# A change to a kernel

A Trainium2 kernel in raw Bass. Each change is traced through the code before it is run; then its result is given, and at the end why.

## The inputs

From the reference program:

~~~python
kernel_name = 'mk_sandwich_d2_jaxref_r8_6951f2'
~~~

The reference program's inputs, by name, type and shape:

~~~text
L0_attn_x: float32 [16, 512, 128]
L0_attn_A: float32 [128]
L0_attn_B: float32 [128, 128]
L0_attn_W: float32 [128, 128]
L0_attn_b: float32 [128]
L0_ffn_n1_w: float32 [128]
L0_ffn_n2_w: float32 [128]
L0_ffn_wq: float32 [128, 128]
L0_ffn_wk: float32 [128, 128]
L0_ffn_wv: float32 [128, 128]
L0_ffn_wo: float32 [128, 128]
L0_ffn_qn_w: float32 [8]
L0_ffn_kn_w: float32 [8]
L0_ffn_gate_w: float32 [4, 128]
L0_ffn_e0_up: float32 [256, 128]
L0_ffn_e0_down: float32 [128, 256]
L0_ffn_e1_w1: float32 [256, 128]
L0_ffn_e1_w2: float32 [256, 128]
L0_ffn_e1_down: float32 [128, 256]
L0_ffn_e2_l1: float32 [256, 128]
L0_ffn_e2_l2: float32 [256, 256]
L0_ffn_e2_l3: float32 [256, 256]
L0_ffn_e2_l4: float32 [128, 256]
L0_ffn_e3_down: float32 [128, 128]
L0_ffn_e3_up: float32 [256, 128]
L0_ffn_e3_out: float32 [128, 256]
L1_attn_Wa_w: float32 [32, 128]
L1_attn_Wa_b: float32 [32]
L1_attn_log_gamma: float32 []
L1_attn_WB_w: float32 [32, 128]
L1_attn_WB_b: float32 [32]
L1_attn_WC_w: float32 [128, 32]
L1_attn_WC_b: float32 [128]
L1_attn_D_skip: float32 [128]
L1_attn_ln_w: float32 [128]
L1_attn_ln_b: float32 [128]
L1_ffn_w_gate: int32 [384, 128]
L1_ffn_w_up: int32 [384, 128]
L1_ffn_w_down: int32 [128, 384]
~~~

## The kernel

This version passes the check below. Parts that the changes do not touch are left out, as marked.

~~~python
import math
from contextlib import ExitStack
import numpy as np
import concourse.bass as bass
from concourse import mybir
F32 = mybir.dt.float32
BF16 = mybir.dt.bfloat16
I32 = mybir.dt.int32
ALU = mybir.AluOpType
ACT = mybir.ActivationFunctionType
AX = mybir.AxisListType
P = 128
B, T, D = 16, 512, 128
NT = T // P
TILES = B * NT
LN_EPS = 1e-5
RMS_EPS = 1.1920929e-07
HEADS, HD = 16, 8
# ... lines 19 to 22 left out
STATE = 32
FREQS = STATE // 2
SLOTS = 6
# ... lines 26 to 35 left out
def constant_table():
# ... lines 37 to 41 left out
    row = np.arange(P)
    same = (row[:, None] // 64 == row[None, :] // 64) & (row[:, None] % PAIRS == row[None, :] % PAIRS)
    put("headmean", same / HD)
    n, f = np.arange(STATE)[:, None], np.arange(FREQS)[None, :]
    turn = 2 * np.pi * ((n * f) % STATE) / STATE
    alt = (-1.0) ** np.arange(STATE)
    re, im = np.cos(turn), -np.sin(turn)
    twice = np.where(f == 0, 1.0, 2.0) / STATE
    dre, dim = np.zeros((P, 2, P)), np.zeros((P, 2, P))
    ire, iim = np.zeros((P, 2, P)), np.zeros((P, 2, P))
    dny, iny = np.zeros((P, 2, 8)), np.zeros((8, 2, P))
    for half in range(2):
        for j in range(4):
            rows, cols = slice(STATE * j, STATE * (j + 1)), slice(FREQS * (4 * half + j), FREQS * (4 * half + j + 1))
            dre[rows, half, cols], dim[rows, half, cols] = re, im
            ire[cols, half, rows], iim[cols, half, rows] = (re * twice).T, (im * twice).T
            dny[rows, half, 4 * half + j] = alt
            iny[4 * half + j, half, rows] = alt / STATE
    put("dft_re", dre.reshape(P, -1)), put("dft_im", dim.reshape(P, -1)), put("dft_ny", dny.reshape(P, -1))
    put("inv_re", ire.reshape(P, -1)), put("inv_im", iim.reshape(P, -1)), put("inv_ny", iny.reshape(8, -1))
# ... lines 62 to 80 stand in the diff
    return max(n, 0) if isinstance(n, int) else n
def in_twos(eng, first, second):
    first(0, 0)
    with eng.Fori(0, B // 2 - 1) as i:
        first(i, 1)
        second(i, 0)
        first(i + 1, 0)
        second(i, 1)
    last = B // 2 - 1
    first(last, 1)
    second(last, 0)
    second(last, 1)
def tiles(buf, b):
    return buf[:, bass.ds(b * NT, NT), :]
def per_tile(stat):
    return stat.unsqueeze(2).to_broadcast([P, NT, D])
def layer_stats(nc, dve, src, stats, moments):
    for t in range(NT):
        nc.vector.bn_stats(stats[:, t, :], src[:, t, :])
    dve.drain()
    for t in range(NT):
        nc.vector.bn_aggr(moments[:, t, :], stats[:, t, :])
    dve.drain()
def build(nc, io):
    with ExitStack() as whole:
        def sb(name, shape, dt=F32, ctx=whole):
            return ctx.enter_context(nc.sbuf_tensor(name, shape, dt))
        X = sb("X", [P, TILES, D])
        XL = sb("XL", [P, TILES, D])
        const = sb("const", [P, NCONST])
        ident = const[:, COLS["ident"][0]:COLS["ident"][1]]
        minus_half = sb("minus_half", [P, 16])
        bank = [whole.enter_context(nc.psum_tensor(f"bank{n}", [P, 512], F32)) for n in range(8)]
# ... lines 114 to 116 left out
        for phase in PHASES:
            with ExitStack() as ctx:
                phase(ctx=ctx, sb=lambda name, shape, dt=F32, ctx=ctx: sb(name, shape, dt, ctx),
                      sem=lambda name, ctx=ctx: ctx.enter_context(nc.semaphore(name)), **common)
def const_part(const, name, rows=P):
    return const[0:rows, COLS[name][0]:COLS[name][1]]
def bcast_rows(ap, n=P):
    return ap.rearrange("(a n) -> a n", a=1).to_broadcast([n, ap.shape[0]])
def column(ap):
    return ap.rearrange("(n a) -> n a", a=1)
def first_layer(nc, io, X, XL, const, ident, minus_half, bank, ctx, sb, sem, scratch):
    BT, WT = sb("s1_BT", [P, P]), sb("s1_WT", [P, P])
    Acol, Arow = sb("s1_A", [P, 1]), sb("s1_Abc", [P, T])
    bias, ones = sb("s1_bias", [1, NT * D]), sb("s1_ones", [1, P])
    stats, moments = sb("s1_stats", [P, NT, 6]), sb("s1_moments", [P, 2, 2, NT, 2])
    ve, rstd = sb("s1_ve", [P, 2, 2, NT]), sb("s1_rstd", [P, 2, 2, NT])
    xl, z = sb("s1_xl", [P, 2, NT, D]), sb("s1_z", [P, 2, NT, D])
    stats2 = sb("s1_stats2", [P, NT, 6])
    xT, h = sb("s1_xT", [P, 2, T]), sb("s1_h", [P, 2, T])
    loaded, x_in = sem("s1_loaded"), [sem(f"s1_x{n}") for n in range(4)]
    filled = sem("s1_filled")
    var1, rstd1, var2, rstd2 = sem("s1_var1"), sem("s1_rstd1"), sem("s1_var2"), sem("s1_rstd2")
    xl_ready, turned, xT_ready, u_ready = sem("s1_xl_ready"), sem("s1_turned"), sem("s1_xT_ready"), sem("s1_u_ready")
    h_ready, y_ready, z_ready, added = sem("s1_h_ready"), sem("s1_y_ready"), sem("s1_z_ready"), sem("s1_added")
    xT_bank, u_bank, y_bank = bank[0:2], bank[2:4], bank[4:6]
    x_dram = io["x"].rearrange("b (t p) f -> p (b t) f", p=P)
    PIECE, LOADS = TILES // 4, 8 * 16
    STAGES, PEELED = 5, 6
    with nc.Block() as block:
        @block.sync
        def _(sp):
            sp.dma_start(const[:, :], io["consts"][:, :]).then_inc(loaded, 16)
            for n in range(4):
                sp.dma_start(X[:, n * PIECE:(n + 1) * PIECE, :], x_dram[:, n * PIECE:(n + 1) * PIECE, :]).then_inc(x_in[n], 16)
                if n == 0:
                    sp.dma_start(BT[:, :], io["BT"][:, :]).then_inc(loaded, 16)
                    sp.dma_start(WT[:, :], io["WT"][:, :]).then_inc(loaded, 16)
                    sp.dma_start(Acol[:, :], column(io["A"])).then_inc(loaded, 16)
                    for t in range(NT):
                        sp.dma_start(bias[:, t * D:(t + 1) * D], io["b"].rearrange("(a f) -> a f", a=1)).then_inc(loaded, 16)
        @block.vector
        def _(dve):
            nc.vector.memset(ones[:, :], 1.0)
            nc.vector.memset(minus_half[:, :], -0.5).then_inc(filled, 1)
            dve.wait_ge(loaded, LOADS)
            nc.vector.tensor_copy(Arow[:, :], Acol[:, :].to_broadcast([P, T]))
            def x_stats(i, p):
                b = 2 * i + p
                if isinstance(b, int):
                    dve.wait_ge(x_in[b * NT // PIECE], 16)
                    if b == PEELED - 1:
                        for n in range(4):
                            dve.wait_ge(x_in[n], 16)
                layer_stats(nc, dve, tiles(X, b), stats, moments[:, p, 0, :, :])
                nc.vector.tensor_scalar(ve[:, p, 0, :], moments[:, p, 0, :, 1], LN_EPS, None, ALU.add).then_inc(var1, 1)
                dve.drain()
            def normalise(i, p):
                b = 2 * i + p
                dve.wait_ge(rstd1, b + 1)
                dve.wait_ge(turned, counted(b - 1))
                for t in range(NT):
                    last = nc.vector.tensor_scalar(xl[:, p, t, :], X[:, b * NT + t, :], moments[:, p, 0, t, 0:1],
                                                   rstd[:, p, 0, t:t + 1], ALU.subtract, ALU.mult)
                last.then_inc(xl_ready, 1)
                dve.drain()
            def scan(i, p):
                b = 2 * i + p
                dve.wait_ge(u_ready, b + 1)
                dve.wait_ge(y_ready, counted(b - 1))
                nc.vector.tensor_tensor_scan(h[:, p, :], Arow[:, :], u_bank[p][:, :], 0.0, ALU.mult, ALU.add).then_inc(h_ready, 1)
            def y_stats(i, p):
                b = 2 * i + p
                dve.wait_ge(y_ready, b + 1)
                layer_stats(nc, dve, y_bank[p][:, :].rearrange("p (t f) -> p t f", t=NT), stats2, moments[:, p, 1, :, :])
                nc.vector.tensor_scalar(ve[:, p, 1, :], moments[:, p, 1, :, 1], LN_EPS, None, ALU.add).then_inc(var2, 1)
                dve.drain()
            def normalise_y(i, p):
                b = 2 * i + p
                dve.wait_ge(rstd2, b + 1)
                dve.wait_ge(added, counted(b - 1))
                for t in range(NT):
                    last = nc.vector.tensor_scalar(z[:, p, t, :], y_bank[p][:, t * P:(t + 1) * P], moments[:, p, 1, t, 0:1],
                                                   rstd[:, p, 1, t:t + 1], ALU.subtract, ALU.mult)
                last.then_inc(z_ready, 1)
                dve.drain()
            pipeline(dve, STAGES, (4, normalise_y), (0, x_stats), (1, normalise), (3, y_stats), (2, scan))
        @block.gpsimd
        def _(pool):
            pool.wait_ge(filled, 1)
            def invert_x(i, p):
                pool.wait_ge(var1, 2 * i + p + 1)
                nc.gpsimd.tensor_tensor(rstd[:, p, 0, :], ve[:, p, 0, :], minus_half[:, 0:NT], ALU.pow).then_inc(rstd1, 1)
            def invert_y(i, p):
                pool.wait_ge(var2, 2 * i + p + 1)
                nc.gpsimd.tensor_tensor(rstd[:, p, 1, :], ve[:, p, 1, :], minus_half[:, 0:NT], ALU.pow).then_inc(rstd2, 1)
            def add(i, p):
                b = 2 * i + p
                pool.wait_ge(z_ready, b + 1)
                nc.gpsimd.tensor_tensor(tiles(X, b), tiles(X, b), z[:, p, :, :], ALU.add).then_inc(added, 1)
            pipeline(pool, STAGES, (4, add), (0, invert_x), (3, invert_y))
        @block.scalar
        def _(act):
            def copy_xT(i, p):
                b = 2 * i + p
                act.wait_ge(turned, b + 1)
                act.wait_ge(u_ready, counted(b - 1))
                nc.scalar.activation(xT[:, p, :], xT_bank[p][:, :], ACT.Copy).then_inc(xT_ready, 1)
            pipeline(act, STAGES, (1, copy_xT))
        @block.tensor
        def _(pe):
            pe.wait_ge(loaded, LOADS)
            pe.wait_ge(filled, 1)
            def turn(i, p):
                b = 2 * i + p
                pe.wait_ge(xl_ready, b + 1)
                pe.wait_ge(xT_ready, counted(b - 1))
                for t in range(NT):
                    last = nc.tensor.transpose(xT_bank[p][:, t * P:(t + 1) * P], xl[:, p, t, :], ident)
                last.then_inc(turned, 1)
            def project(i, p):
                b = 2 * i + p
                pe.wait_ge(xT_ready, b + 1)
                pe.wait_ge(h_ready, counted(b - 1))
                nc.tensor.matmul(u_bank[p][:, :], BT[:, :], xT[:, p, :], start=True, stop=True).then_inc(u_ready, 1)
            def output(i, p):
                b = 2 * i + p
                pe.wait_ge(h_ready, b + 1)
                pe.wait_ge(z_ready, counted(b - 1))
# ... lines 245 to 248 left out
                last.then_inc(y_ready, 1)
            pipeline(pe, STAGES, (3, output), (2, project), (1, turn))
ROWS = SLOTS * HD * 2
SHIFTED = ROWS + 6
def qkv_layer(nc, io, X, XL, const, ident, minus_half, bank, ctx, sb, sem, scratch):
    STAGES = 6
    Wq, Wk, Wv = sb("q_Wq", [P, D]), sb("q_Wk", [P, D]), sb("q_Wv", [P, D])
    cols = sb("q_cols", [P, 4])
    stats, moments = sb("q_stats", [P, NT, 6]), sb("q_moments", [P, 2, NT, 2])
    ve, rstd = sb("q_ve", [P, 2, 2, NT]), sb("q_rstd", [P, 2, 2, NT])
    h, hT = sb("q_h", [P, 2, NT, D]), sb("q_hT", [P, 2, T])
# ... lines 260 to 262 left out
    loaded, filled = sem("q_loaded"), sem("q_filled")
    var1, rstd1, h_ready, turned, hT_ready = sem("q_var"), sem("q_rstd"), sem("q_h_ready"), sem("q_turned"), sem("q_hT_ready")
# ... lines 265 to 271 left out
    with nc.Block() as block:
# ... lines 273 to 292 left out
        def _(dve):
# ... lines 294 to 296 left out
            def x_stats(i, p):
                layer_stats(nc, dve, tiles(X, 2 * i + p), stats, moments[:, p, :, :])
                nc.vector.tensor_scalar(ve[:, p, 0, :], moments[:, p, :, 1], LN_EPS, None, ALU.add)
                nc.vector.tensor_scalar(ve[:, p, 1, :], moments[:, p, :, 1], 1.0 + RMS_EPS, LN_EPS * RMS_EPS, ALU.mult,
                                        ALU.add).then_inc(var1, 1)
                dve.drain()
            def normalise(i, p):
                b = 2 * i + p
                dve.wait_ge(rstd1, b + 1)
                dve.wait_ge(turned, counted(b - 1))
                for t in range(NT):
                    nc.vector.tensor_scalar(XL[:, b * NT + t, :], X[:, b * NT + t, :], moments[:, p, t, 0:1], rstd[:, p, 0, t:t + 1],
                                            ALU.subtract, ALU.mult)
                    last = nc.vector.tensor_scalar(h[:, p, t, :], X[:, b * NT + t, :], moments[:, p, t, 0:1], rstd[:, p, 1, t:t + 1],
                                                   ALU.subtract, ALU.mult)
                last.then_inc(h_ready, 1)
                dve.drain()
# ... lines 314 to 326 left out
        def _(pool):
            def invert(i, p):
                pool.wait_ge(var1, 2 * i + p + 1)
                nc.gpsimd.tensor_tensor(rstd[:, p, :, :], ve[:, p, :, :], minus_half[:, 0:2 * NT].rearrange("p (a t) -> p a t", a=2),
                                        ALU.pow).then_inc(rstd1, 1)
# ... lines 332 to 372 left out
        def _(pe):
            pe.wait_ge(loaded, 96)
            def turn(i, p):
# ... lines 376 to 381 left out
            def project(i, p):
# ... lines 383 to 427 left out
def attention_layer(nc, io, X, XL, const, ident, minus_half, bank, ctx, sb, sem, scratch):
# ... lines 429 to 440 left out
    loaded, prepared = sem("a_loaded"), sem("a_prepared")
# ... lines 442 to 446 left out
    pv_done, outT_ready, turned, ao_ready = sem("a_pv_done"), sem("a_outT_ready"), sem("a_turned"), sem("a_ao_ready")
# ... lines 448 to 471 left out
    with nc.Block() as block:
        @block.sync
        def _(sp):
            sp.dma_start(Wo[:, :], io["WoT"][:, :]).then_inc(loaded, 16)
            sp.wait_ge(prepared, 3)
            def load(b, p):
                for hf in range(2):
# ... lines 479 to 481 left out
                    for par in range(2):
                        src = stack[bass.ds(b, 1), :, :, par * 64:par * 64 + 64, :].rearrange("a c k (d r) n -> (a c) k d r n", r=PAIRS)
                        slot = 0
                        for c in range(3):
                            rows = slice((par * SLOTS + slot) * HD, (par * SLOTS + slot + 3 - c) * HD)
# ... lines 487 to 501 left out
        def _(pe):
            pe.wait_ge(loaded, 16)
            pe.wait_ge(prepared, 5)
            def step(kind, g, k, b, p):
# ... lines 506 to 579 left out
        def _(act):
            act.wait_ge(prepared, 5)
            def step(kind, g, k, b, p):
# ... lines 583 to 600 left out
                if kind == "shift":
# ... lines 602 to 605 left out
                    for part in range(3):
                        for par in range(2):
                            row = ROWS + 3 * par + part
# ... lines 609 to 612 left out
        def _(dve):
# ... lines 614 to 627 left out
            def step(kind, g, k, b, p):
# ... lines 629 to 661 left out
        def _(pool):
            pool.wait_ge(prepared, 5)
            def step(kind, g, k, b, p):
# ... lines 665 to 688 left out
EXPERTS = 4
HC2 = 2
MOE_ORDER = [("up", "e0u", "x", 1, 2), ("up", "e1a", "x", 1, 2), ("up", "e1b", "x", 1, 2), ("up", "e2a", "x", 1, 2),
# ... lines 692 to 697 left out
def expert_layer(nc, io, X, XL, const, ident, minus_half, bank, ctx, sb, sem, scratch):
    STAGES = 6
    W = {name: sb(f"e_{name}", [P, n, HC2 * P if name != "e3a" else P]) for name, n in
# ... lines 701 to 704 left out
    stats, moments = sb("e_stats", [P, NT, 6]), sb("e_moments", [P, NT, 2])
    stats2, moments2 = sb("e_stats2", [P, NT, 6]), sb("e_moments2", [P, 2, NT, 2])
    ve, rstd = sb("e_ve", [P, 2, 2, NT]), sb("e_rstd", [P, 2, 2, NT])
# ... lines 708 to 714 left out
    loaded, filled = sem("e_loaded"), sem("e_filled")
    names = "var1 rstd1 var2 rstd2 xf_ready turned xfT_ready logits_ready logits_taken diff_ready exp_ready up_ready act_done mul_done out_ready out_taken z_ready added"
    (var1, rstd1, var2, rstd2, xf_ready, turned, xfT_ready, logits_ready, logits_taken, diff_ready, exp_ready, up_ready, act_done,
     mul_done, out_ready, out_taken, z_ready, added) = (sem("e_" + x) for x in names.split())
# ... lines 719 to 723 left out
    LOADS = 16 * (len(W) + EXPERTS + 2)
# ... lines 725 to 738 left out
    with nc.Block() as block:
# ... lines 740 to 749 left out
        def _(pe):
            pe.wait_ge(loaded, LOADS)
            def turn(i, p):
# ... lines 753 to 757 left out
                last.then_inc(turned, 1)
# ... lines 759 to 791 left out
            half = MOE_ORDER.index(("out", 1)) + 1
# ... lines 793 to 795 left out
        def _(act):
            act.wait_ge(loaded, LOADS)
            def copy_xfT(i, p):
                b = 2 * i + p
                act.wait_ge(turned, b + 1)
                nc.scalar.activation(xfT[:, p, :], xT_bank[:, :], ACT.Copy, scale=n2w[:, 0:1]).then_inc(xfT_ready, 1)
# ... lines 802 to 817 left out
        def _(pool):
            nc.gpsimd.memset(euler[:, :], math.e)
            pool.drain()
            def invert_x(i, p):
                pool.wait_ge(var1, 2 * i + p + 1)
                nc.gpsimd.tensor_tensor(rstd[:, p, 0, :], ve[:, p, 0, :], minus_half[:, 0:NT], ALU.pow).then_inc(rstd1, 1)
            def exponentials(i, p):
                pool.wait_ge(diff_ready, 2 * i + p + 1)
                nc.gpsimd.tensor_tensor(pr[:, :, :].rearrange("p t e -> p (t e)"), euler[:, :],
                                        part[:, :, :].rearrange("p t e -> p (t e)"), ALU.pow).then_inc(exp_ready, 1)
            def invert_y(i, p):
                pool.wait_ge(var2, 2 * i + p + 1)
                nc.gpsimd.tensor_tensor(rstd[:, p, 1, :], ve[:, p, 1, :], minus_half[:, 0:NT], ALU.pow).then_inc(rstd2, 1)
            def add(i, p):
                b = 2 * i + p
                pool.wait_ge(z_ready, b + 1)
                nc.gpsimd.tensor_tensor(tiles(X, b), tiles(X, b), z[:, p, :, :], ALU.add).then_inc(added, 1)
            pipeline(pool, STAGES, (5, add), (0, invert_x), (2, exponentials), (4, invert_y))
        @block.vector
        def _(dve):
            earlier = const_part(const, "earlier").rearrange("p (i j) -> p i j", i=EXPERTS)
            def f_stats(i, p):
# ... lines 840 to 842 left out
                nc.vector.scalar_tensor_tensor(ve[:, p, 0, :], moments[:, :, 1], RMS_EPS, top[:, :], ALU.add, ALU.add).then_inc(var1, 1)
                dve.drain()
            def scale(i, p):
                b = 2 * i + p
                dve.wait_ge(rstd1, b + 1)
                dve.wait_ge(turned, counted(b - 1))
# ... lines 849 to 902 left out
            def combine(i, p, n_out):
                b, e = 2 * i + p, MOE_OUTS[n_out]
                dve.wait_ge(out_ready, b * EXPERTS + n_out + 1)
                for t in range(NT):
                    acc = XL[:, b * NT + t, MASKED:D]
                    last = nc.vector.scalar_tensor_tensor(acc, out_bank[n_out % 2][:, t * WIDE:(t + 1) * WIDE],
                                                          wts[:, t, e:e + 1], acc, ALU.mult, ALU.add)
                last.then_inc(out_taken, 1)
                dve.drain()
            def y_stats(i, p):
                layer_stats(nc, dve, tiles(XL, 2 * i + p), stats2, moments2[:, p, :, :])
                nc.vector.tensor_scalar(ve[:, p, 1, :], moments2[:, p, :, 1], LN_EPS, None, ALU.add).then_inc(var2, 1)
                dve.drain()
            def normalise_y(i, p):
                b = 2 * i + p
                dve.wait_ge(rstd2, b + 1)
                dve.wait_ge(added, counted(b - 1))
                for t in range(NT):
                    last = nc.vector.tensor_scalar(z[:, p, t, :], XL[:, b * NT + t, :], moments2[:, p, t, 0:1], rstd[:, p, 1, t:t + 1],
                                                   ALU.subtract, ALU.mult)
                last.then_inc(z_ready, 1)
                dve.drain()
# ... lines 925 to 954 stand in the diff
    squares, mag = sb("s3_squares", [P, 2, SETS, T]), sb("s3_mag", [P, SETS, T])
    An, Un, Hn, gn = (sb(f"s3_{x}", [8, SETS, T]) for x in ("An", "Un", "Hn", "gn"))
    two = sb("s3_two", [P, 1])
    by, ends = sb("s3_by", [P, 3, 4, SETS * CHUNKS]), sb("s3_ends", [P, 2, 4, SETS * CHUNKS])
    loaded, gamma_ready = sem("s3_loaded"), sem("s3_gamma")
# ... lines 960 to 965 stand in the diff
            sp.dma_start(WaT[:, :], io["WaT"][:, :]).then_inc(loaded, 16)
            sp.dma_start(WBT[:, :], io["WBT"][:, :]).then_inc(loaded, 16)
            sp.dma_start(WCT[:, :], io["WCT4"][:, :]).then_inc(loaded, 16)
            for n, name in enumerate(("ln_w", "ln_b", "Wa_b4", "WB_b4")):
# ... lines 970 to 1042 stand in the diff
    ny = const_part(const, "dft_ny")
    hp_h = HP[:, :, :, :].rearrange("p (c k) m s -> p c k (m s)", c=2)
    with nc.Block() as block:
        @block.tensor
        def _(pe):
            for n, (src, mat) in enumerate(((a_in, re), (a_in, im), (u_in, re), (u_in, im))):
                for s in range(SETS):
                    for half in range(2):
                        last = nc.tensor.matmul(bank[2 * n + s][:, :], mat[:, half * P:(half + 1) * P], src[:, 2 * s + half, :],
                                                start=(half == 0), stop=(half == 1))
                    last.then_inc(spec_ready, 1)
            for n, src in enumerate((a_in, u_in)):
                for s in range(SETS):
                    pe.wait_ge(spec_taken, 2 * n + s + 1)
                    for half in range(2):
                        last = nc.tensor.matmul(bank[2 * n + s][0:8, :], ny[:, half * 8:half * 8 + 8], src[:, 2 * s + half, :],
                                                start=(half == 0), stop=(half == 1))
                    last.then_inc(spec_ready, 1)
        @block.scalar
        def _(act):
            for n in range(4):
                for s in range(SETS):
                    act.wait_ge(spec_ready, 2 * n + s + 1)
                    dst = A[:, n % 2, s, :] if n < 2 else hp_h[:, n % 2, 0, s * T:(s + 1) * T]
                    nc.scalar.activation(dst, bank[2 * n + s][:, :], ACT.Copy).then_inc(spec_taken, 1)
                if n == 1:
                    act.drain()
                    nc.scalar.activation(squares[:, :, :, :], A[:, :, :, :], ACT.Square).then_inc(squared, 1)
            for n, dst in enumerate((An, Un)):
                for s in range(SETS):
                    act.wait_ge(spec_ready, 8 + 2 * n + s + 1)
                    nc.scalar.activation(dst[:, s, :], bank[2 * n + s][0:8, :], ACT.Copy)
            act.drain()
            nc.scalar.activation(gn[:, :, :], An[:, :, :], ACT.Abs)
            act.wait_ge(mag2_ready, 1)
            nc.scalar.activation(mag[:, :, :], squares[:, 0, :, :], ACT.Sqrt).then_inc(mag_ready, 1)
            act.wait_ge(clamped, 1)
            nc.scalar.activation(mag[:, :, :], mag[:, :, :], ACT.Sigmoid, scale=-2.0, bias=two[:, :])
            nc.scalar.activation(gn[:, :, :], gn[:, :, :], ACT.Sigmoid, scale=-2.0, bias=two[0:8, :]).then_inc(gate_ready, 1)
# ... lines 1082 to 1087 stand in the diff
            dve.wait_ge(mag_ready, 1)
            nc.vector.tensor_scalar(mag[:, :, :], mag[:, :, :], 1e-8, None, ALU.max)
            nc.vector.tensor_scalar(gn[:, :, :], gn[:, :, :], 1e-8, None, ALU.max).then_inc(clamped, 1)
            dve.wait_ge(gate_ready, 1)
            dve.wait_ge(spec_taken, 8)
            for c in range(2):
                nc.vector.tensor_tensor(A[:, c, :, :], A[:, c, :, :], mag[:, :, :], ALU.mult)
            nc.vector.tensor_tensor(An[:, :, :], An[:, :, :], gn[:, :, :], ALU.mult)
            dve.drain()
            for s in range(SETS):
                nc.vector.tensor_tensor_scan(Hn[:, s, :], An[:, s, :], Un[:, s, :], 0.0, ALU.mult, ALU.add)
            Am = A[:, :, :, :].rearrange("p c s (k t) -> p c (s k) t", t=CHUNK)
            M = SETS * CHUNKS
            by_re, by_im, step = by[:, 0, :, :], by[:, 1, :, :], by[:, 2, :, :]
            def times(dst, left_re, left_im, right):
                nc.vector.tensor_tensor(dst[0], left_re, right, ALU.mult)
# ... lines 1104 to 1129 left out
                    nc.vector.tensor_copy(new[:, 2 * c + 1, :, d:], v[2][:, 2 * c + 1])
                nc.vector.tensor_copy(new[:, :, :, 0:d], cur[:, :, :, 0:d])
                dve.drain()
                now, d = 1 - now, 2 * d
            flat = squares[:, :, :, :].rearrange("p c s (k t) -> p c s k t", t=CHUNK)
            hp5 = HP[:, :, :, :].rearrange("p q (s k) t -> p q s k t", s=SETS)
            carry = ends[:, now, :, :].rearrange("p q (s k) -> p q s k", s=SETS)
            n = CHUNKS - 1
            for c in range(2):
                for half, (x, y) in enumerate(((1, 2 * c), (3, 2 - 2 * c))):
                    nc.vector.tensor_tensor(flat[:, half, :, 1:, :], hp5[:, x, :, 1:, :],
                                            carry[:, y, :, 0:n].unsqueeze(3).to_broadcast([P, SETS, n, CHUNK]), ALU.mult)
                dve.drain()
                nc.vector.tensor_tensor(flat[:, 0, :, 1:, :], flat[:, 0, :, 1:, :], flat[:, 1, :, 1:, :],
                                        ALU.subtract if c == 0 else ALU.add)
                dve.drain()
# ... lines 1146 to 1227 stand in the diff
    raw = sb("s4_raw", [P, 3, HIDDEN], I32)
    wg, wu, wd = sb("s4_wg", [P, HIDDEN]), sb("s4_wu", [P, HIDDEN]), sb("s4_wd", [P, HC, D])
    stats, moments = sb("s4_stats", [P, NT, 6]), sb("s4_moments", [P, 2, 2, NT, 2])
    stats2 = sb("s4_stats2", [P, NT, 6])
    ve, rstd = sb("s4_ve", [P, 2, 2, NT]), sb("s4_rstd", [P, 2, 2, NT])
    xl, z = sb("s4_xl", [P, 2, NT, D]), sb("s4_z", [P, 2, NT, D])
    xT, yT = sb("s4_xT", [P, 2, T]), sb("s4_yT", [P, 2, T])
    silu, hid = sb("s4_silu", [P, 2, T]), sb("s4_hid", [P, 2, HC, T])
    loaded, scaled = sem("s4_loaded"), sem("s4_scaled")
    var1, rstd1, var2, rstd2 = sem("s4_var1"), sem("s4_rstd1"), sem("s4_var2"), sem("s4_rstd2")
    xl_ready, turned, xT_ready = sem("s4_xl_ready"), sem("s4_turned"), sem("s4_xT_ready")
    gate_ready, up_ready, silu_ready = sem("s4_gate_ready"), sem("s4_up_ready"), sem("s4_silu_ready")
    hid_ready, yT_ready, yT_copied, y_ready = sem("s4_hid_ready"), sem("s4_yT_ready"), sem("s4_yT_copied"), sem("s4_y_ready")
    z_ready, added, stored = sem("s4_z_ready"), sem("s4_added"), sem("s4_stored")
    xT_bank, yT_bank, y_bank, gate_bank, up_bank = bank[0], bank[1], bank[2:4], bank[4:6], bank[6:8]
    out_dram = io["out"].rearrange("b (t p) f -> p (b t) f", p=P)
    with nc.Block() as block:
        @block.sync
        def _(sp):
            sp.dma_start(raw[:, 0, :], io["w_gateT"][:, :]).then_inc(loaded, 16)
            sp.dma_start(raw[:, 1, :], io["w_upT"][:, :]).then_inc(loaded, 16)
            sp.dma_start(raw[:, 2, :].rearrange("p (c f) -> p c f", c=HC),
                         io["w_downT"].rearrange("(c p) f -> p c f", p=P)).then_inc(loaded, 16)
            with sp.Fori(0, B) as b:
                sp.wait_ge(added, b + 1)
                sp.dma_start(out_dram[:, bass.ds(b * NT, NT), :], tiles(X, b)).then_inc(stored, 16)
            sp.wait_ge(stored, 16 * B)
        @block.vector
        def _(dve):
            dve.wait_ge(loaded, 48)
            scale = float(np.float32(1.0 / 127.0))
            nc.vector.tensor_scalar(wg[:, :], raw[:, 0, :], scale, None, ALU.mult)
            nc.vector.tensor_scalar(wu[:, :], raw[:, 1, :], scale, None, ALU.mult)
            nc.vector.tensor_scalar(wd[:, :, :], raw[:, 2, :].rearrange("p (c f) -> p c f", c=HC), scale, None,
                                    ALU.mult).then_inc(scaled, 1)
            def x_stats(i, p):
                b = 2 * i + p
                layer_stats(nc, dve, tiles(X, b), stats, moments[:, p, 0, :, :])
                nc.vector.tensor_scalar(ve[:, p, 0, :], moments[:, p, 0, :, 1], LN_EPS, None, ALU.add).then_inc(var1, 1)
                dve.drain()
            def normalise(i, p):
                b = 2 * i + p
                dve.wait_ge(rstd1, b + 1)
                dve.wait_ge(turned, counted(b - 1))
                for t in range(NT):
                    last = nc.vector.tensor_scalar(xl[:, p, t, :], X[:, b * NT + t, :], moments[:, p, 0, t, 0:1],
                                                   rstd[:, p, 0, t:t + 1], ALU.subtract, ALU.mult)
                last.then_inc(xl_ready, 1)
                dve.drain()
            def gate(i, p):
                b = 2 * i + p
                dve.wait_ge(yT_ready, counted(b - 1))
                for c in range(HC):
                    dve.wait_ge(silu_ready, HC * b + c + 1)
                    dve.wait_ge(up_ready, HC * b + c + 1)
                    nc.vector.tensor_tensor(hid[:, p, c, :], silu[:, (p + c) % 2, :], up_bank[(p + c) % 2][:, :], ALU.mult).then_inc(hid_ready, 1)
            def y_stats(i, p):
                b = 2 * i + p
                dve.wait_ge(y_ready, b + 1)
                layer_stats(nc, dve, y_bank[p][:, :].rearrange("p (t f) -> p t f", t=NT), stats2, moments[:, p, 1, :, :])
                nc.vector.tensor_scalar(ve[:, p, 1, :], moments[:, p, 1, :, 1], LN_EPS, None, ALU.add).then_inc(var2, 1)
                dve.drain()
            def normalise_y(i, p):
                b = 2 * i + p
                dve.wait_ge(rstd2, b + 1)
                dve.wait_ge(added, counted(b - 1))
                for t in range(NT):
                    last = nc.vector.tensor_scalar(z[:, p, t, :], y_bank[p][:, t * P:(t + 1) * P], moments[:, p, 1, t, 0:1],
                                                   rstd[:, p, 1, t:t + 1], ALU.subtract, ALU.mult)
                last.then_inc(z_ready, 1)
                dve.drain()
            pipeline(dve, STAGES, (5, normalise_y), (0, x_stats), (1, normalise), (4, y_stats), (2, gate))
        @block.gpsimd
        def _(pool):
            def invert_x(i, p):
                pool.wait_ge(var1, 2 * i + p + 1)
                nc.gpsimd.tensor_tensor(rstd[:, p, 0, :], ve[:, p, 0, :], minus_half[:, 0:NT], ALU.pow).then_inc(rstd1, 1)
            def invert_y(i, p):
                pool.wait_ge(var2, 2 * i + p + 1)
                nc.gpsimd.tensor_tensor(rstd[:, p, 1, :], ve[:, p, 1, :], minus_half[:, 0:NT], ALU.pow).then_inc(rstd2, 1)
            def add(i, p):
                b = 2 * i + p
                pool.wait_ge(z_ready, b + 1)
                nc.gpsimd.tensor_tensor(tiles(X, b), tiles(X, b), z[:, p, :, :], ALU.add).then_inc(added, 1)
            pipeline(pool, STAGES, (5, add), (0, invert_x), (4, invert_y))
        @block.scalar
        def _(act):
            def copy_xT(i, p):
                b = 2 * i + p
                act.wait_ge(turned, b + 1)
                act.wait_ge(up_ready, counted(HC * (b - 1)))
                nc.scalar.activation(xT[:, p, :], xT_bank[:, :], ACT.Copy).then_inc(xT_ready, 1)
            def silus(i, p):
                b = 2 * i + p
                for c in range(HC):
                    act.wait_ge(gate_ready, HC * b + c + 1)
                    act.wait_ge(hid_ready, counted(HC * b + c - 1))
                    nc.scalar.activation(silu[:, (p + c) % 2, :], gate_bank[(p + c) % 2][:, :], ACT.Silu).then_inc(silu_ready, 1)
            def copy_yT(i, p):
                b = 2 * i + p
                act.wait_ge(yT_ready, b + 1)
                act.wait_ge(y_ready, counted(b - 1))
                nc.scalar.activation(yT[:, p, :], yT_bank[:, :], ACT.Copy).then_inc(yT_copied, 1)
            pipeline(act, STAGES, (3, copy_yT), (2, silus), (1, copy_xT))
        @block.tensor
        def _(pe):
            pe.wait_ge(scaled, 1)
            def turn(i, p):
# ... lines 1336 to 1340 left out
                last.then_inc(turned, 1)
            def gate_and_up(i, p):
                b = 2 * i + p
                pe.wait_ge(xT_ready, b + 1)
                for c in range(HC):
                    pe.wait_ge(silu_ready, counted(HC * b + c - 1))
                    nc.tensor.matmul(gate_bank[(p + c) % 2][:, :], wg[:, c * P:(c + 1) * P], xT[:, p, :], start=True,
                                     stop=True).then_inc(gate_ready, 1)
                    pe.wait_ge(hid_ready, counted(HC * b + c - 1))
# ... lines 1350 to 1358 left out
            def turn_y(i, p):
                b = 2 * i + p
                pe.wait_ge(yT_copied, b + 1)
                pe.wait_ge(z_ready, counted(b - 1))
                for t in range(NT):
                    last = nc.tensor.transpose(y_bank[p][:, t * P:(t + 1) * P], yT[:, p, t * P:(t + 1) * P], ident)
                last.then_inc(y_ready, 1)
            pipeline(pe, STAGES, (4, turn_y), (3, down), (2, gate_and_up), (1, turn))
def load_only(nc, io, X, XL, const, ident, minus_half, bank, ctx, sb, sem, scratch):
    l = sem("lo_in")
    with nc.Block() as block:
        @block.sync
        def _(sp):
            sp.dma_start(const[:, :], io["consts"][:, :]).then_inc(l, 16)
            sp.dma_start(X[:, :, :], io["x"].rearrange("b (t p) f -> p (b t) f", p=P)).then_inc(l, 16)
# ... lines 1374 to 1377 left out
def store_only(nc, io, X, XL, const, ident, minus_half, bank, ctx, sb, sem, scratch):
    out_done = sem("so_out")
    with nc.Block() as block:
        @block.sync
        def _(sp):
            sp.dma_start(io["out"].rearrange("b (t p) f -> p (b t) f", p=P), X[:, :, :]).then_inc(out_done, 16)
            sp.wait_ge(out_done, 16)
PHASES = [first_layer, qkv_layer, attention_layer, expert_layer, spectral_layer, swiglu_layer]
def laid_out(v):
# ... lines 1387 to 1391 left out
    return {
# ... lines 1393 to 1401 left out
        "WaT": t(a["L1_attn_Wa_w"]), "WBT": t(a["L1_attn_WB_w"]), "WCT4": np.tile(t(a["L1_attn_WC_w"]), (4, 1)),
# ... lines 1403 to 1413 left out
    arrays, io = {}, {}
# ... lines 1415 to 1417 left out
        io[name] = nc.dram_tensor(f"in_{name}", a.shape, _mybir.dt.from_np(a.dtype), kind="ExternalInput").ap()
# ... lines 1419 to 1422 left out
~~~

## The check

Each version is built for the chip and then run in the instruction-level simulator with its race detector on. The run must end, and the outputs must be finite and agree with the reference within bounds. A version can fail by a data race, a semaphore race, a deadlock, NaN or inf, wrong values, a read of memory that it has not written, or a refusal by the build. The simulator fills memory that was never written with NaN and refuses most reads of bytes that still belong to an earlier tile.

## Change 1, to the kernel above

~~~diff
--- before.py
+++ after.py
@@ -62,19 +62,19 @@
     e = np.arange(4)
     put("earlier", np.tile((e[None, :] < e[:, None]).astype(float).reshape(1, 16), (P, 1)))
     return c.astype(np.float32)
-def pipeline(eng, depth, *stages):
-    lead = depth + 1 + (depth + 1) % 2
+def pipeline(eng, depth, *stages, unroll=2):
+    lead = -(-(depth + 1) // unroll) * unroll
     def peeled(step):
         for s, work in stages:
             if 0 <= step - s < B:
-                work((step - s) // 2, (step - s) % 2)
+                work((step - s) // unroll, (step - s) % unroll)
     for step in range(lead):
         peeled(step)
-    with eng.Fori(0, (B - lead) // 2) as i:
-        for odd in range(2):
+    with eng.Fori(0, (B - lead) // unroll) as i:
+        for n in range(unroll):
             for s, work in stages:
-                p = (odd - s) % 2
-                work(i + (lead + odd - s - p) // 2, p)
+                p = (n - s) % unroll
+                work(i + (lead + n - s - p) // unroll, p)
     for step in range(B, B + depth - 1):
         peeled(step)
 def counted(n):
@@ -925,30 +925,16 @@
             pipeline(dve, STAGES, (3, weights), (3, multiply), (3, lambda i, p: combine(i, p, 0)), (5, normalise_y), (0, f_stats),
                      (1, scale), (3, lambda i, p: combine(i, p, 1)), (2, differences), (4, y_stats),
                      (3, lambda i, p: combine(i, p, 2)), (3, lambda i, p: combine(i, p, 3)))
-def staged(eng, first, second, count, unroll):
-    def after(i, p):
-        return (i, p + 1) if p + 1 < unroll else (i + 1, 0)
-    trips = count // unroll
-    first(0, 0)
-    if trips > 1:
-        with eng.Fori(0, trips - 1) as i:
-            for p in range(unroll):
-                first(*after(i, p))
-                second(i, p)
-    for p in range(unroll):
-        if p + 1 < unroll:
-            first(trips - 1, p + 1)
-        second(trips - 1, p)
 CHUNK = 16
 CHUNKS = T // CHUNK
 SETS = 2
 def spectral_layer(nc, io, X, XL, const, ident, minus_half, bank, ctx, sb, sem, scratch):
     WaT, WBT, WCT = sb("s3_WaT", [P, STATE]), sb("s3_WBT", [P, STATE]), sb("s3_WCT", [P, D])
     cols = sb("s3_cols", [P, 6])
-    skip_w, out_b = sb("s3_skip_w", [P, D]), sb("s3_out_b", [P, D])
-    stats, moments = sb("s3_stats", [P, NT, 6]), sb("s3_moments", [P, NT, 2])
-    ve, rstd = sb("s3_ve", [P, 2, NT]), sb("s3_rstd", [P, 2, NT])
-    xn, xnT = sb("s3_xn", [P, NT, D]), sb("s3_xnT", [P, T])
+    skip_w, out_b, ones = sb("s3_skip_w", [P, D]), sb("s3_out_b", [P, NT * D]), sb("s3_ones", [P, P])
+    stats, moments = sb("s3_stats", [P, NT, 6]), sb("s3_moments", [P, 2, NT, 2])
+    ve, rstd = sb("s3_ve", [P, 2, 2, NT]), sb("s3_rstd", [P, 2, 2, NT])
+    xn, xnT = sb("s3_xn", [P, 2, NT, D]), sb("s3_xnT", [P, 2, T])
     a_in, u_in = sb("s3_a", [P, 4, T]), sb("s3_u", [P, 4, T])
     A = sb("s3_A", [P, 2, SETS, T])
     HP = sb("s3_HP", [P, 4, SETS * CHUNKS, CHUNK])
@@ -960,6 +946,7 @@
     var1, rstd1 = sem("s3_var1"), sem("s3_rstd1")
     xn_ready, turned, xnT_ready, au_ready, au_taken = (sem(f"s3_{x}") for x in ("xn_ready", "turned", "xnT_ready", "au_ready", "au_taken"))
     xnT_bank, a_bank, u_bank = bank[0], bank[1], bank[2]
+    LOADS = 16 * (9 + NT)
     with nc.Block() as block:
         @block.sync
         def _(sp):
@@ -970,73 +957,74 @@
                 sp.dma_start(cols[:, n:n + 1], column(io[name])).then_inc(loaded, 16)
             sp.dma_start(cols[:, 4:5], io["log_gamma"].rearrange("(a n) -> a n", a=1).to_broadcast([P, 1])).then_inc(loaded, 16)
             sp.dma_start(skip_w[:, :], bcast_rows(io["D_skip"])).then_inc(loaded, 16)
-            sp.dma_start(out_b[:, :], bcast_rows(io["WC_b"])).then_inc(loaded, 16)
+            for t in range(NT):
+                sp.dma_start(out_b[:, t * D:(t + 1) * D], bcast_rows(io["WC_b"])).then_inc(loaded, 16)
         @block.vector
         def _(dve):
-            def moments_of(i, p):
-                b = 4 * i + p
-                layer_stats(nc, dve, tiles(X, b), stats, moments)
-                nc.vector.tensor_scalar(ve[:, 0, :], moments[:, :, 1], LN_EPS, None, ALU.add)
-                nc.vector.tensor_scalar(ve[:, 1, :], moments[:, :, 1], 1.0 + LN_EPS, LN_EPS * LN_EPS, ALU.mult,
+            dve.wait_ge(gamma_ready, 1)
+            def x_stats(i, p):
+                q = p % 2
+                layer_stats(nc, dve, tiles(X, 4 * i + p), stats, moments[:, q, :, :])
+                nc.vector.tensor_scalar(ve[:, q, 0, :], moments[:, q, :, 1], LN_EPS, None, ALU.add)
+                nc.vector.tensor_scalar(ve[:, q, 1, :], moments[:, q, :, 1], 1.0 + LN_EPS, LN_EPS * LN_EPS, ALU.mult,
                                         ALU.add).then_inc(var1, 1)
+                dve.drain()
+            def normalise(i, p):
+                b, q = 4 * i + p, p % 2
                 dve.wait_ge(rstd1, b + 1)
-                dve.wait_ge(turned, b)
-                for t in range(NT):
-                    nc.vector.tensor_scalar(XL[:, b * NT + t, :], X[:, b * NT + t, :], moments[:, t, 0:1], rstd[:, 0, t:t + 1],
+                dve.wait_ge(turned, counted(b - 1))
+                for t in range(NT):
+                    nc.vector.tensor_scalar(XL[:, b * NT + t, :], X[:, b * NT + t, :], moments[:, q, t, 0:1], rstd[:, q, 0, t:t + 1],
                                             ALU.subtract, ALU.mult)
-                    last = nc.vector.tensor_scalar(xn[:, t, :], X[:, b * NT + t, :], moments[:, t, 0:1], rstd[:, 1, t:t + 1],
+                    last = nc.vector.tensor_scalar(xn[:, q, t, :], X[:, b * NT + t, :], moments[:, q, t, 0:1], rstd[:, q, 1, t:t + 1],
                                                    ALU.subtract, ALU.mult)
                 last.then_inc(xn_ready, 1)
                 dve.drain()
             def times_gamma(i, p):
                 if p == 3:
                     dve.wait_ge(au_taken, i + 1)
-                    if isinstance(i, int):
-                        dve.wait_ge(gamma_ready, 1)
                     nc.vector.tensor_scalar(a_in[:, i, :], a_in[:, i, :], cols[:, 5:6], None, ALU.mult)
-            dve.wait_ge(gamma_ready, 1)
-            staged(dve, moments_of, times_gamma, B, 4)
+            pipeline(dve, 4, (1, normalise), (0, x_stats), (3, times_gamma), unroll=4)
         @block.gpsimd
         def _(pool):
             def invert(i, p):
-                b = 4 * i + p
-                pool.wait_ge(var1, b + 1)
-                nc.gpsimd.tensor_tensor(rstd[:, :, :], ve[:, :, :], minus_half[:, 0:2 * NT].rearrange("p (a t) -> p a t", a=2),
+                q = p % 2
+                pool.wait_ge(var1, 4 * i + p + 1)
+                nc.gpsimd.tensor_tensor(rstd[:, q, :, :], ve[:, q, :, :], minus_half[:, 0:2 * NT].rearrange("p (a t) -> p a t", a=2),
                                         ALU.pow).then_inc(rstd1, 1)
-            staged(pool, invert, lambda i, p: None, B, 4)
+            pipeline(pool, 4, (0, invert), unroll=4)
         @block.scalar
         def _(act):
-            act.wait_ge(loaded, 160)
+            act.wait_ge(loaded, LOADS)
             nc.scalar.activation(cols[:, 5:6], cols[:, 4:5], ACT.Sigmoid).then_inc(gamma_ready, 1)
             def copy_xnT(i, p):
                 b = 4 * i + p
                 act.wait_ge(turned, b + 1)
-                act.wait_ge(au_ready, b)
-                nc.scalar.activation(xnT[:, :], xnT_bank[:, :], ACT.Identity, scale=cols[:, 0:1], bias=cols[:, 1:2]).then_inc(xnT_ready, 1)
+                act.wait_ge(au_ready, counted(b - 1))
+                nc.scalar.activation(xnT[:, p % 2, :], xnT_bank[:, :], ACT.Identity, scale=cols[:, 0:1], bias=cols[:, 1:2]).then_inc(xnT_ready, 1)
             def take(i, p):
                 if p == 3:
                     act.wait_ge(au_ready, 4 * i + 4)
                     nc.scalar.activation(u_in[:, i, :], u_bank[:, :], ACT.Identity, bias=cols[:, 3:4])
                     nc.scalar.activation(a_in[:, i, :], a_bank[:, :], ACT.Tanh, bias=cols[:, 2:3]).then_inc(au_taken, 1)
-            staged(act, copy_xnT, take, B, 4)
+            pipeline(act, 4, (2, take), (1, copy_xnT), unroll=4)
         @block.tensor
         def _(pe):
-            pe.wait_ge(loaded, 160)
+            pe.wait_ge(loaded, LOADS)
             def turn(i, p):
                 b = 4 * i + p
                 pe.wait_ge(xn_ready, b + 1)
                 pe.wait_ge(xnT_ready, b)
                 for t in range(NT):
-                    last = nc.tensor.transpose(xnT_bank[:, t * P:(t + 1) * P], xn[:, t, :], ident)
+                    last = nc.tensor.transpose(xnT_bank[:, t * P:(t + 1) * P], xn[:, p % 2, t, :], ident)
                 last.then_inc(turned, 1)
             def project(i, p):
-                b = 4 * i + p
-                pe.wait_ge(xnT_ready, b + 1)
+                pe.wait_ge(xnT_ready, 4 * i + p + 1)
                 pe.wait_ge(au_taken, i)
                 rows = slice(STATE * p, STATE * (p + 1))
-                nc.tensor.matmul(a_bank[rows, :], WaT[:, :], xnT[:, :], start=True, stop=True)
-                nc.tensor.matmul(u_bank[rows, :], WBT[:, :], xnT[:, :], start=True, stop=True).then_inc(au_ready, 1)
-            staged(pe, turn, project, B, 4)
+                nc.tensor.matmul(a_bank[rows, :], WaT[:, :], xnT[:, p % 2, :], start=True, stop=True)
+                nc.tensor.matmul(u_bank[rows, :], WBT[:, :], xnT[:, p % 2, :], start=True, stop=True).then_inc(au_ready, 1)
+            pipeline(pe, 4, (2, project), (1, turn), unroll=4)
     spec_ready, spec_taken, squared, mag2_ready = sem("s3_spec_ready"), sem("s3_spec_taken"), sem("s3_squared"), sem("s3_mag2")
     mag_ready, clamped, gate_ready = sem("s3_mag_ready"), sem("s3_clamped"), sem("s3_gate")
     re, im = const_part(const, "dft_re"), const_part(const, "dft_im")
@@ -1082,6 +1070,7 @@
         @block.vector
         def _(dve):
             nc.vector.memset(two[:, :], 2.0)
+            nc.vector.memset(ones[:, :], 1.0)
             nc.vector.memset(HP[:, :, :, :].rearrange("p (c k) m s -> p c k (m s)", c=2)[:, :, 1, :], 0.0)
             dve.wait_ge(squared, 1)
             nc.vector.tensor_tensor(squares[:, 0, :, :], squares[:, 0, :, :], squares[:, 1, :, :], ALU.add).then_inc(mag2_ready, 1)
@@ -1146,82 +1135,81 @@
                 nc.vector.tensor_tensor(hp5[:, 2 * c, :, 1:, :], hp5[:, 2 * c, :, 1:, :], flat[:, 0, :, 1:, :], ALU.add)
                 dve.drain()
     hT = sb("s3_hT", [P, 2, T])
-    y, z, skip = sb("s3_y", [P, NT, D]), sb("s3_z", [P, 2, NT, D]), sb("s3_skip", [P, 2, NT, D])
-    stats2, moments2 = sb("s3_stats2", [P, NT, 6]), sb("s3_moments2", [P, NT, 2])
+    y, z, skip = (sb(f"s3_{x}", [P, 2, NT, D]) for x in ("y", "z", "skip"))
+    stats2, moments2 = sb("s3_stats2", [P, NT, 6]), sb("s3_moments2", [P, 2, NT, 2])
     h_ready, h_taken, y_ready, y_taken = (sem(f"s3_{x}") for x in ("h_ready", "h_taken", "y_ready", "y_taken"))
     skip_ready, var2, rstd2, z_ready, added = (sem(f"s3_{x}") for x in ("skip_ready", "var2", "rstd2", "z_ready", "added"))
     ire, iim, iny = const_part(const, "inv_re"), const_part(const, "inv_im"), const_part(const, "inv_ny", 8)
-    h_bank = bank[0:2]
-    y_bank = bank[2:4]
-    none = lambda i, p: None
+    h_bank, y_bank = bank[0:2], bank[2:4]
     with nc.Block() as block:
         @block.tensor
         def _(pe):
             def states(i, p):
-                if p % 4:
-                    return
                 half = p // 4
-                lhs = slice(half * P, (half + 1) * P)
-                pe.wait_ge(h_taken, 2 * i + half)
-                nc.tensor.matmul(h_bank[half][:, :], ire[:, lhs], hp_h[:, 0, 0, bass.ds(i * T, T)], start=True, stop=False)
-                nc.tensor.matmul(h_bank[half][:, :], iim[:, lhs], hp_h[:, 1, 0, bass.ds(i * T, T)], start=False, stop=False)
-                nc.tensor.matmul(h_bank[half][:, :], iny[:, lhs], Hn[:, i, :], start=False, stop=True).then_inc(h_ready, 1)
+                if p % 4 == 0:
+                    lhs = slice(half * P, (half + 1) * P)
+                    pe.wait_ge(h_taken, counted(2 * i + half - 1))
+                    nc.tensor.matmul(h_bank[half][:, :], ire[:, lhs], hp_h[:, 0, 0, bass.ds(i * T, T)], start=True, stop=False)
+                    nc.tensor.matmul(h_bank[half][:, :], iim[:, lhs], hp_h[:, 1, 0, bass.ds(i * T, T)], start=False, stop=False)
+                    nc.tensor.matmul(h_bank[half][:, :], iny[:, lhs], Hn[:, i, :], start=False, stop=True).then_inc(h_ready, 1)
             def output(i, p):
                 b, j, half = 8 * i + p, p % 4, p // 4
-                if j == 0:
-                    pe.wait_ge(h_taken, 2 * i + half + 1)
-                pe.wait_ge(y_taken, b)
+                pe.wait_ge(h_taken, 2 * i + half + 1)
+                pe.wait_ge(y_taken, counted(b - 1))
                 rows = slice(STATE * j, STATE * (j + 1))
-                for t in range(NT):
-                    last = nc.tensor.matmul(y_bank[0][:, t * P:(t + 1) * P], hT[rows, half, t * P:(t + 1) * P], WCT[rows, :],
-                                            start=True, stop=True)
+                row = slice(STATE * j, STATE * j + 1)
+                nc.tensor.matmul(y_bank[p % 2][:, :], ones[row, :], out_b[row, :], start=True, stop=False)
+                for t in range(NT):
+                    last = nc.tensor.matmul(y_bank[p % 2][:, t * P:(t + 1) * P], hT[rows, half, t * P:(t + 1) * P], WCT[rows, :],
+                                            start=False, stop=(t == NT - 1))
                 last.then_inc(y_ready, 1)
-            staged(pe, states, output, B, 8)
+            pipeline(pe, 4, (1, output), (0, states), unroll=8)
         @block.scalar
         def _(act):
             def take(i, p):
-                if p % 4:
-                    return
                 half = p // 4
-                act.wait_ge(h_ready, 2 * i + half + 1)
-                act.wait_ge(y_ready, 8 * i + 4 * half)
-                nc.scalar.activation(hT[:, half, :], h_bank[half][:, :], ACT.Copy).then_inc(h_taken, 1)
-            staged(act, take, none, B, 8)
+                if p % 4 == 0:
+                    act.wait_ge(h_ready, 2 * i + half + 1)
+                    act.wait_ge(y_ready, counted(8 * i + 4 * half - 4))
+                    nc.scalar.activation(hT[:, half, :], h_bank[half][:, :], ACT.Copy).then_inc(h_taken, 1)
+            pipeline(act, 4, (0, take), unroll=8)
         @block.gpsimd
         def _(pool):
             def skips(i, p):
                 b = 8 * i + p
-                if not (isinstance(b, int) and b == 0):
-                    pool.wait_ge(y_taken, b - 1)
-                nc.gpsimd.tensor_tensor(skip[:, p % 2, :, :], tiles(XL, b), skip_w[:, :].unsqueeze(1).to_broadcast([P, NT, D]), ALU.mult)
-                pool.drain()
-                nc.gpsimd.tensor_tensor(skip[:, p % 2, :, :], skip[:, p % 2, :, :], out_b[:, :].unsqueeze(1).to_broadcast([P, NT, D]),
-                                        ALU.add).then_inc(skip_ready, 1)
+                pool.wait_ge(y_taken, counted(b - 1))
+                nc.gpsimd.tensor_tensor(skip[:, p % 2, :, :], tiles(XL, b), skip_w[:, :].unsqueeze(1).to_broadcast([P, NT, D]),
+                                        ALU.mult).then_inc(skip_ready, 1)
+            def invert(i, p):
+                pool.wait_ge(var2, 8 * i + p + 1)
+                nc.gpsimd.tensor_tensor(rstd[:, p % 2, 1, :], ve[:, p % 2, 1, :], minus_half[:, 0:NT], ALU.pow).then_inc(rstd2, 1)
             def add(i, p):
                 b = 8 * i + p
-                pool.wait_ge(var2, b + 1)
-                nc.gpsimd.tensor_tensor(rstd[:, 1, :], ve[:, 1, :], minus_half[:, 0:NT], ALU.pow).then_inc(rstd2, 1)
                 pool.wait_ge(z_ready, b + 1)
                 nc.gpsimd.tensor_tensor(tiles(X, b), tiles(X, b), z[:, p % 2, :, :], ALU.add).then_inc(added, 1)
-            staged(pool, skips, add, B, 8)
+            pipeline(pool, 4, (0, skips), (2, invert), (3, add), unroll=8)
         @block.vector
         def _(dve):
-            def tail(i, p):
-                b = 8 * i + p
+            def add_skip(i, p):
+                b, q = 8 * i + p, p % 2
                 dve.wait_ge(y_ready, b + 1)
                 dve.wait_ge(skip_ready, b + 1)
-                nc.vector.tensor_tensor(y[:, :, :], y_bank[0][:, :].rearrange("p (t f) -> p t f", t=NT), skip[:, p % 2, :, :],
+                nc.vector.tensor_tensor(y[:, q, :, :], y_bank[q][:, :].rearrange("p (t f) -> p t f", t=NT), skip[:, q, :, :],
                                         ALU.add).then_inc(y_taken, 1)
                 dve.drain()
-                layer_stats(nc, dve, y, stats2, moments2)
-                nc.vector.tensor_scalar(ve[:, 1, :], moments2[:, :, 1], LN_EPS, None, ALU.add).then_inc(var2, 1)
+                layer_stats(nc, dve, y[:, q, :, :], stats2, moments2[:, q, :, :])
+                nc.vector.tensor_scalar(ve[:, q, 1, :], moments2[:, q, :, 1], LN_EPS, None, ALU.add).then_inc(var2, 1)
+                dve.drain()
+            def normalise_y(i, p):
+                b, q = 8 * i + p, p % 2
                 dve.wait_ge(rstd2, b + 1)
-                for t in range(NT):
-                    last = nc.vector.tensor_scalar(z[:, p % 2, t, :], y[:, t, :], moments2[:, t, 0:1], rstd[:, 1, t:t + 1],
+                dve.wait_ge(added, counted(b - 1))
+                for t in range(NT):
+                    last = nc.vector.tensor_scalar(z[:, q, t, :], y[:, q, t, :], moments2[:, q, t, 0:1], rstd[:, q, 1, t:t + 1],
                                                    ALU.subtract, ALU.mult)
                 last.then_inc(z_ready, 1)
                 dve.drain()
-            staged(dve, none, tail, B, 8)
+            pipeline(dve, 4, (2, add_skip), (3, normalise_y), unroll=8)
 def swiglu_layer(nc, io, X, XL, const, ident, minus_half, bank, ctx, sb, sem, scratch):
     HC = HIDDEN // P
     STAGES = 6
~~~

### Trace

1. Hunks, in order.
   - `pipeline` gains `unroll=2`; lead, index and trip arithmetic change.
   - `staged` is deleted.
   - Spectral buffers: `out_b` becomes [P, NT*D]; `ones` is new; `moments`, `ve`, `rstd`, `xn`, `xnT` gain a dimension of 2.
   - `LOADS` is added; `out_b` is loaded by NT DMAs.
   - Block one (x_stats, normalise, invert, copy, take, turn, project, times_gamma; banks 0 to 2) moves to `pipeline(..., 4, unroll=4)`.
   - Block two gains a memset of `ones`.
   - Block three (states, output, take, skips, invert, add, add_skip, normalise_y; banks 0 to 3) moves to `unroll=8`; the bias goes through the PE; `y`, `moments2` and `y_bank` are doubled.

2. `pipeline` with `unroll=2`: old lead `depth + 1 + (depth + 1) % 2`, new lead the ceiling to a multiple of 2. Depth 5 gives 6 and 6; depth 6 gives 8 and 8. Other layers are unaltered.

3. `pipeline(4, unroll=4)`: lead is 8, Fori runs 2 trips, the tail is steps 16 to 18. For s=3, n=2: p=3, index i+(8+2-3-3)//4 = i+1, so b=7 at step 10 and b=11 at step 14; b=15 falls at step 18. For s=2, n=1: i+1, p=3, b=7 at step 9. With unroll=8, lead is 8 and there is one trip: s=1, n=0 gives p=7, index i+0, b=7; s=0, n=0 gives i+1, p=0, b=8. Every b from 0 to 15 occurs once, and `a_in[:, i, :]` and `Hn[:, i, :]` stay below 4 and 2.

4. Loads: WaT, WBT, WCT (3), four columns, log_gamma, skip_w make 9; plus 4 for out_b is 13, so 208 = `16 * (9 + NT)`. Exact. The four bias DMAs cover columns 0 to 511 of every partition.

5. Block one, DVE. Step k runs normalise(k-1), x_stats(k), times_gamma(k-3). Can x_stats(b) overwrite `ve[:, q]` before invert(b-2) read it? normalise(b-1), just earlier, waits `rstd1` >= b, which covers invert(b-2). `moments[:, q]` was last read by normalise(b-2), which ends in `dve.drain()`. The shared `stats` is protected by drains in `layer_stats`. invert(b) overwrites `rstd[:, q]` only after `var1` reaches b+1, an increment issued after the drained normalise(b-2). Closed.

6. `xn[:, q]`: normalise(b) waits `turned` >= b-1, so turn(b-2) is done. Single `xnT_bank`: turn(b) waits `xnT_ready` >= b, so copy(b-1) is done. `xnT[:, p % 2]`: copy(b) waits `au_ready` >= b-1, so project(b-2) is done. Parity agrees since 4i is even.

7. `a_bank` and `u_bank`: project(4) at PE step 6 waits `au_taken` >= 1. take(3) is ACT step 5, waiting `au_ready` >= 4 from project(3) at PE step 5. project(3) needs copy(3), ACT step 4. On ACT step 5 take(3) precedes copy(4), and project(3) precedes turn(4), so nothing circular appears. times_gamma(3) at DVE step 6 waits take(3), whose chain needs only normalise(3), DVE step 4. Last group: b=15, take at step 17, gamma at step 18. The removed inner `gamma_ready` wait is covered by the wait at the head; ACT produces gamma after loads alone, so that head wait ends.

8. Block two: the `ones` memset is followed by nothing that reads it in that block. The reader is the PE in the next `nc.Block`, just as `HP` and `Hn` cross the same boundary. All 128 partitions are written.

9. Bias matmul: `ones[row, :]` is [1, 128] at partition 32j and `out_b[row, :]` is [1, 512] at the same partition, giving [128, 512] fp32, exactly one bank. Row start 0/32/64/96 is what the Trainium skill's TensorE page permits for a tile position. Could different row tiles write one bank together, which the PSUM page says collides? Within one b, the bias and the four output matmuls all use row tile j; b+1 takes the other bank, and b+2 waits `y_taken` >= b+1, so the bank has been read. Closed.

10. Accumulation: the bias has `start=True` over the whole bank, setting bits on all 512 columns; the four slices follow with `start=False` on disjoint columns and add once each. On the PSUM page `last_mm` has no effect on hardware, so `stop` only at t=3 changes no sum. MATMULs complete in program order per the TensorE page, so `last.then_inc(y_ready, 1)` covers the bias too. The sum hT·WC + bias + XL·skip equals the former one.

11. `states` and `take`, with m = 2i+half: states waits `h_taken` >= m-1, so bank m-2 was taken. take waits `y_ready` >= 4m-4, so the last output reading `hT[:, half]` (b = 4(m-2)+3, that is 4m-5) is done. Values for m=3: 2 and 8. output waits `h_taken` >= m+1 for every j. PE step 8 runs output(7) then states(8): output(7) needs h_taken 2 (produced at step 4) and y_taken 6, both downstream of earlier outputs.

12. Tail. Pool step k: skips(k), invert(k-2), add(k-3). DVE step k: add_skip(k-2), normalise_y(k-3). skips(k) waits `y_taken` >= k-1, so add_skip(k-2) released `skip[:, q]`; that needs only skips(k-2). normalise_y(k-3) needs `rstd2` >= k-2 from invert at Pool step k-1, and `added` >= k-4 from add(k-5) at step k-2. add(k-3) needs normalise_y(k-3), which depends on no later Pool step. Run at k=3: skips(3) needs y_taken 2, add_skip(1); invert(1) needs var2 2; add(0) needs z_ready 1. No cycle.

13. Overwrites there: add_skip(b) at DVE step b+2 writes `y`, `moments2`, `ve` of parity q after normalise_y(b-2), step b+1, which drained and had waited for invert(b-2). invert(b) writes `rstd[:, q, 1, :]` after var2 b+1, also past that drain. `z[:, q]` is guarded by `added` >= b-1. Within add_skip, `dve.drain()` separates `y` from its statistics. The dropped Pool drain went with the second skip operation.

14. Other checks: GpSimd operands are all SBUF. Added space is about 8 KiB, and the phase stays well under the Trainium skill's 208 KiB. Each semaphore raised by compute instructions here is incremented by one engine only, and `loaded` is waited for at its total, `LOADS`, so waits have one meaning. Deleted `staged` has no printed remaining caller; some layers' lines are left out.

15. Forecast: the riskiest new access is the K=1 bias matmul into a `y_bank` shared every second batch; `pe.wait_ge(y_taken, counted(b - 1))` closes it. No fault was found, so a pass is expected, with small doubt left for builder rules on partition-96 single-row operands.

Verdict before the run: it passes the check (chance of passing: 88 in 100).

### Result

The version passed the check.

## Why change 1 passed

A near version failed with a data race:

~~~text
PsumBankConflict: PSUM bank conflict (core 0): PE WRITE(bank3) and the earlier PE WRITE(bank3) both use PSUM bank 3, partitions 0-31, and nothing orders them: the earlier instruction is PE instruction #6033 and engine PE is only synchronized with PE instructions through #6027. PSUM collision: two Tensor Engine matmuls from different row tiles (stationary operands at SBUF partitions 0 and 32, tiling mode 32x128) write the same PSUM bank quadrant (partitions 0-127 and 0-127) without ordering. The PE array runs different row tiles of one tiling mode concurrently; on trn2 this is NRT error 1004 (PSUM_COLLISION) at 4 or more fp32 columns per matmul and silently wrong sums at 1-2 columns.
[cut]
~~~

From that version to this one:

~~~diff
--- before.py
+++ after.py
@@ -932,5 +932,5 @@
     WaT, WBT, WCT = sb("s3_WaT", [P, STATE]), sb("s3_WBT", [P, STATE]), sb("s3_WCT", [P, D])
     cols = sb("s3_cols", [P, 6])
-    skip_w, out_b, ones = sb("s3_skip_w", [P, D]), sb("s3_out_b", [1, NT * D]), sb("s3_ones", [1, P])
+    skip_w, out_b, ones = sb("s3_skip_w", [P, D]), sb("s3_out_b", [P, NT * D]), sb("s3_ones", [P, P])
     stats, moments = sb("s3_stats", [P, NT, 6]), sb("s3_moments", [P, 2, NT, 2])
     ve, rstd = sb("s3_ve", [P, 2, 2, NT]), sb("s3_rstd", [P, 2, 2, NT])
@@ -959,5 +959,5 @@
             sp.dma_start(skip_w[:, :], bcast_rows(io["D_skip"])).then_inc(loaded, 16)
             for t in range(NT):
-                sp.dma_start(out_b[:, t * D:(t + 1) * D], io["WC_b"].rearrange("(a f) -> a f", a=1)).then_inc(loaded, 16)
+                sp.dma_start(out_b[:, t * D:(t + 1) * D], bcast_rows(io["WC_b"])).then_inc(loaded, 16)
         @block.vector
         def _(dve):
@@ -1158,5 +1158,6 @@
                 pe.wait_ge(y_taken, counted(b - 1))
                 rows = slice(STATE * j, STATE * (j + 1))
-                nc.tensor.matmul(y_bank[p % 2][:, :], ones[:, :], out_b[:, :], start=True, stop=False)
+                row = slice(STATE * j, STATE * j + 1)
+                nc.tensor.matmul(y_bank[p % 2][:, :], ones[row, :], out_b[row, :], start=True, stop=False)
                 for t in range(NT):
                     last = nc.tensor.matmul(y_bank[p % 2][:, t * P:(t + 1) * P], hT[rows, half, t * P:(t + 1) * P], WCT[rows, :],
~~~

The new bias matmul starts an accumulation that the four output matmuls continue in the same bank, with no wait between them on the PE queue. The output operands `hT[rows, half, ...]` and `WCT[rows, :]` start at partition 32j.

The line that keeps this right is `row = slice(STATE * j, STATE * j + 1)`. With it, `ones[row, :]` and `out_b[row, :]` also start at 32j, so all five matmuls of a batch use one row tile. For this, `out_b` and `ones` are [P, ...] and `bcast_rows` fills every partition of `out_b`.

The near version used `ones[:, :]` and `out_b[:, :]` of one partition, so the bias always sat on row tile 0. At j=0 the tiles agree. At p=1 the outputs sit at partition 32 and `y_bank[1]` is bank 3. That matches the message's "partitions 0 and 32" and "bank 3", so the pair is likely the bias and the first output matmul of b=1.

The deciding rule is in the message and in the Trainium skill's PSUM page: different row tiles of one tiling mode may not write one PSUM bank quadrant together, and software must order them. Across batches, `pe.wait_ge(y_taken, counted(b - 1))` orders reuse of a bank; it stands in both versions.

On a chip. No chip run of this version is shown, and a pass in the simulator leaves that open.

The trace in hindsight. The forecast was right, and step 9 decided it: "all use row tile j".

Step 15 is incomplete where it says that `pe.wait_ge(y_taken, counted(b - 1))` "closes it". That wait is unchanged in the near version, which failed; within one batch the closing line for the new matmul is `row = slice(STATE * j, STATE * j + 1)`.

Step 12 is false in "that needs only skips(k-2)". add_skip(k-2) also waits `y_ready` >= k-1 from the PE. The no-cycle finding still stands, since output needs no later Pool step.

Step 1 is inexact where it lists `y_bank` as doubled: `y_bank` was `bank[2:4]` before the change too, and only its use grew, from `y_bank[0]` to both banks.

Step 8 rested on an analogy with `HP` and `Hn` for order across blocks, and step 14 on left-out lines for `staged`. The pass settles both for this check, along with step 15's doubt about single-row operands at partition 96.

To carry over. When a bias or seed matmul is added to a PSUM accumulation whose other matmuls contract over a 32-partition slice, check that its operands start at the same partition as theirs for every slice index, not only the first.
